# A change to a kernel

A Trainium2 kernel in Tile. Each change is traced through the code before it is run; then its result is given, and at the end why.

## The inputs

The reference program's inputs, by name, type and shape:

~~~text
x: float32 [64, 256, 256]
adj: float32 [256, 256]
L0_gnn_W1: float32 [512, 256]
L0_gnn_b1: float32 [256]
L0_gnn_W2: float32 [256, 1]
L0_gnn_b2: float32 [1]
L0_gnn_Wa: float32 [256, 256]
L0_gnn_ba: float32 [256]
L0_gnn_Wm: float32 [256, 256]
L0_gnn_bm: float32 [256]
L0_gnn_beta1: float32 []
L0_gnn_beta2: float32 []
L0_gnn_beta3: float32 []
L1_gnn_W1: float32 [512, 256]
L1_gnn_b1: float32 [256]
L1_gnn_W2: float32 [256, 1]
L1_gnn_b2: float32 [1]
L1_gnn_Wa: float32 [256, 256]
L1_gnn_ba: float32 [256]
L1_gnn_Wm: float32 [256, 256]
L1_gnn_bm: float32 [256]
L1_gnn_beta1: float32 []
L1_gnn_beta2: float32 []
L1_gnn_beta3: float32 []
L2_gnn_W1: float32 [256, 256]
L2_gnn_W2: float32 [256]
L2_gnn_b2: float32 [1]
L2_gnn_bias2: float32 [256]
L3_gnn_W1: float32 [512, 256]
L3_gnn_b1: float32 [256]
L3_gnn_W2: float32 [256, 1]
L3_gnn_b2: float32 [1]
L3_gnn_Wa: float32 [256, 256]
L3_gnn_ba: float32 [256]
L3_gnn_Wm: float32 [256, 256]
L3_gnn_bm: float32 [256]
L3_gnn_beta1: float32 []
L3_gnn_beta2: float32 []
L3_gnn_beta3: float32 []
~~~

## The kernel

This version passes the check below. Parts that the changes do not touch are left out, as marked.

~~~python
from contextlib import ExitStack, nullcontext
import concourse.bass as bass
import concourse.tile as tile
from concourse import mybir
from concourse.masks import make_identity
from concourse._compat import with_exitstack
FP = mybir.dt.float32
FR = mybir.dt.float32r
I32 = mybir.dt.int32
AF = mybir.ActivationFunctionType
ALU = mybir.AluOpType
AX = mybir.AxisListType
P = 128
B, N, D = 64, 256, 256
GNN = ("L0_gnn_", "L1_gnn_", "L3_gnn_")
LAST = GNN[2]
LEFT = 64
REST, DIAGONAL, BLOCKS = 0, 1, 5
EARLY = slice(0, BLOCKS + 16)
LATE = slice(BLOCKS + 16, BLOCKS + 32)
FETCHED = [(0, 0, 0), (1, 0, 0), (0, 1, 0), (1, 1, 1), (0, 1, 2), (1, 1, 3)]
MADE = [(k, m, i) for m in range(2) for k in range(2) for i in range(4) if (k, m, i) not in FETCHED]
V_FIRST = (2, 3)
FETCHES = [
    [(0, 0), (1, 0), (0, 1), (1, 1), (2, 0), (3, 0)],
    [(-1, 0), (2, 1), (3, 1), (-1, 1), (4, 0), (5, 0), (4, 1), (5, 1)],
]
PLAN = {
    (GNN[0], "a"): "MLOLLLTTFFLLLOTLFTTRLNFTTLLTNTFLEMLTLTFWLTW",
    (GNN[0], "b"): "LOLLLFTTLFLLTTOLLTTLRWLTNELFLFTTMFLMNFWTTLT",
    (GNN[1], "a"): "LTLOLLTOLLFLFMLLTLTLLLLLRWTTTLETLLTLTLLLLLFLFLMLTLFWLFLTL",
    (GNN[1], "b"): "LOLLTLTOLLLMLFLLLTLFTLLLRWTTLEFLLLTTLLLFLLLLLTTWLMLLFLFTT",
    (LAST, "a"): "LLLOMTLFOFTLLNNTTNNNRTTFTNLTTTNNEWNTFMFFWT",
    (LAST, "b"): "LLMFLTFTLOTTOLRTTNTWNFTNTTEFNNNMNFTTWLNLNF",
    None: "WWMMOOLLLLLLLLTTTTTTFFRETTTTFFFF",
}
VEC = {}
for _l in GNN:
    for _n in ("b1", "W2", "ba", "bm"):
        VEC[_l + _n] = len(VEC)
VEC["L2_gnn_W2"] = len(VEC)
SCA = {}
for _l in GNN:
    for _n in ("b2", "beta1", "beta2", "beta3"):
        SCA[_l + _n] = len(SCA)
SCA["L2_gnn_b2"] = len(SCA)
def blk(c):
    return slice(c * P, (c + 1) * P)
def quarter(q):
    return slice(q * 64, (q + 1) * 64)
class Noting:
    def __init__(self, engine):
        self.engine = engine
    def __getattr__(self, op):
        def issue(*a, **k):
            self.last = getattr(self.engine, op)(*a, **k)
            return self.last
        return issue
class Scratch:
    def __init__(self, *free):
        self.free = [[t, 0, size] for t, size in free]
    def tile(self, shape, dtype, name):
        n = 1
        for x in shape[1:]:
            n *= x
        it = next(x for x in self.free if x[1] + n <= x[2])
        t = it[0][0 : shape[0], it[1] : it[1] + n]
        it[1] += n
        return t if len(shape) == 2 else t.rearrange("p (x y) -> p x y", y=shape[2])
@with_exitstack
def adj_seq_kernel(ctx: ExitStack, tc: tile.TileContext, a: dict, out: bass.AP):
    nc = tc.nc
    tensor, vector, scalar = Noting(nc.tensor), Noting(nc.vector), Noting(nc.scalar)
    mm = tensor.matmul
    def behind(engine):
        return tc.issue_after(engine.last.ins)
    def soon():
        return tc.high_priority(offset=1000)
    const = ctx.enter_context(tc.tile_pool(name="const", bufs=1))
    ident = const.tile([P, P], FP, name="ident")
    make_identity(nc, ident)
    adj = const.tile([P, 2, N], FP, name="adj")
    nc.sync.dma_start(out=adj, in_=a["adj"].rearrange("(c p) v -> p c v", p=P))
    vecs = const.tile([P, len(VEC), 2], FP, name="vecs")
    nc.scalar.dma_start(out=vecs, in_=a["vecs"])
    scas = const.tile([P, len(SCA)], FP, name="scas")
    nc.scalar.dma_start(out=scas, in_=a["scas"].partition_broadcast(P))
    def row(name, source):
        t = const.tile([P, D], FP, name=name)
        nc.scalar.dma_start(out=t, in_=source.partition_broadcast(P))
        return t
    def vec(name, c):
        return vecs[:, VEC[name], c : c + 1]
    def sca(name):
        return scas[:, SCA[name] : SCA[name] + 1]
    w1, wa, wm, b1row, w2row, zbias = {}, {}, {}, {}, {}, {}
    def pre_weights(l):
        w1[l] = const.tile([P, 2, 2, D], FP, name=l + "w1")
        for k in range(2):
            nc.sync.dma_start(
                out=w1[l][:, :, k, :], in_=a[l + "W1"][k * D : k * D + D].rearrange("(c p) e -> p c e", p=P)
            )
        b1row[l] = row(l + "b1row", a["rows"][VEC[l + "b1"]])
        w2row[l] = row(l + "w2row", a["rows"][VEC[l + "W2"]])
    def z_weights(l):
        for kept, n, beta in ((wm, "Wm", "beta3"), (wa, "Wa", "beta2")):
            kept[l] = const.tile([P, 2, D], FP, name=l + n)
            nc.sync.dma_start(out=kept[l], in_=a[l + n].rearrange("(c p) e -> p c e", p=P))
            scalar.mul(kept[l], kept[l], sca(l + beta))
        zbias[l] = const.tile([P, 2], FP, name=l + "zbias")
        zb = const.tile([P, 2], FP, name=l + "zb")
        vector.tensor_scalar(zb, vecs[:, VEC[l + "ba"], :], sca(l + "beta2"), None, ALU.mult)
        vector.scalar_tensor_tensor(
            zbias[l], vecs[:, VEC[l + "bm"], :], sca(l + "beta3"), zb, ALU.mult, ALU.add
        )
    pre_weights(GNN[0])
    halfb2 = {}
    for l in GNN:
        halfb2[l] = const.tile([P, 1], FP, name=l + "halfb2")
        vector.tensor_scalar(halfb2[l], sca(l + "b2"), 0.5, None, ALU.mult)
    ones = const.tile([P, P], FP, name="ones")
    nc.gpsimd.memset(ones, 1.0)
    halves = (slice(0, 64), slice(64, P))
    def counts(keep, pool, pc):
        mask = pool.tile([P, 2, N], FP, name="mask")
# ... lines 126 to 130 left out
        upto = pool.tile([P, 8, 64], FP, name="upto")
        flat = mask.rearrange("p m v -> p (m v)")
        vector.tensor_tensor_scan(upto.rearrange("p s v -> p (s v)"), flat, flat, 0.0, ALU.add, ALU.bypass)
        past = pool.tile([P, 8], FP, name="past")
        vector.memset(past, 0.0)
        vector.tensor_copy(past[:, 1:8], upto[:, 0:7, 63])
        deg = pool.tile([P, 8], FP, name="deg")
        vector.tensor_tensor(deg, upto[:, :, 63], past, ALU.subtract)
        lower = pool.tile([P, P], FP, name="lower")
        same = pool.tile([P, P], FP, name="same")
        other = pool.tile([P, P], FP, name="other")
# ... lines 142 to 151 left out
        mm(out=t[:, 0:8], lhsT=lower, rhs=deg, start=True, stop=True)
        mm(out=t[:, 8:16], lhsT=same, rhs=deg, start=True, stop=True)
        first = keep.tile([P, 8], FP, name="first")
        vector.tensor_copy(first, t[:, 0:8])
        last = keep.tile([P, 8], FP, name="last")
        vector.tensor_tensor(last, first, deg, ALU.add)
        over = pool.tile([P, 8], FP, name="over")
        vector.tensor_scalar(over, t[:, 8:16], -128.0, 0.0, ALU.add, ALU.max)
        begin = keep.tile([P, 9], FP, name="begin")
# ... lines 161 to 163 left out
        mm(out=t[:, 0:1], lhsT=other, rhs=begin[:, 8:9], start=True, stop=True)
        vector.tensor_scalar(begin, begin, t[:, 0:1], None, ALU.add)
        number = keep.tile([P, 8, 64], FP, name="number")
        shift = pool.tile([P, 8], FP, name="shift")
# ... lines 168 to 171 left out
    many = const.tile([1, 1], I32, name="many")
    with tc.tile_pool(name="pc", bufs=2, space=bass.MemoryType.PSUM) as pc, tc.tile_pool(name="cnt", bufs=1) as cnt:
        numbers = counts(const, cnt, lambda: pc.tile([P, 16], FP, tag="pc", name="pc"))
        end = pc.tile([1, 1], FP, name="end")
        mm(out=end, lhsT=ident[:, P - 1 : P], rhs=numbers[2][:, 8:9], start=True, stop=True)
# ... lines 177 to 180 left out
    zbrow = const.tile([P, D], FP, name="zbrow")
    bias2 = const.tile([P, D], FP, name="bias2")
    w2q = const.tile([P, 2, D + 1], FP, name="w2q")
    def attention_weights(one, psum):
        nc.scalar.dma_start(out=bias2, in_=a["L2_gnn_bias2"].partition_broadcast(P))
        nc.sync.dma_start(out=w2q[:, :, 0:D], in_=a["L2_gnn_W1T"].rearrange("(c p) e -> p c e", p=P))
        w2n = one.tile([P, 2, D], FP, tag="own", name="w2n")
        nc.sync.dma_start(out=w2n, in_=a["L2_gnn_W1"].rearrange("(c p) e -> p c e", p=P))
        t = psum().rearrange("p a b -> p (a b)")
        for m in range(2):
            for c in range(2):
                mm(out=t[:, m : m + 1], lhsT=w2n[:, c, blk(m)], rhs=vec("L2_gnn_W2", c), start=c == 0, stop=c == 1)
        vector.tensor_copy(w2q[:, :, D], t[:, 0:2])
    def last_bias(one):
        bmrow = one.tile([P, D], FP, tag="hb", name="bmrow")
        nc.scalar.dma_start(out=zbrow, in_=a["rows"][VEC[LAST + "ba"]].partition_broadcast(P))
        nc.scalar.dma_start(out=bmrow, in_=a["rows"][VEC[LAST + "bm"]].partition_broadcast(P))
        vector.tensor_scalar(zbrow, zbrow, sca(LAST + "beta2"), None, ALU.mult)
        vector.scalar_tensor_tensor(zbrow, bmrow, sca(LAST + "beta3"), zbrow, ALU.mult, ALU.add)
    def other_weights(one, psum):
        for l in GNN:
            z_weights(l)
            if l != GNN[0]:
                pre_weights(l)
            if l == GNN[1]:
                attention_weights(one, psum)
        last_bias(one)
    def open_pools(stack):
        pool = lambda name, bufs, **k: stack.enter_context(tc.tile_pool(name=name, bufs=bufs, **k))
        k = dict(fm=pool("fm", 2), wk=pool("wk", 2), one=pool("one", 1))
        k["ps"] = pool("ps", 4, space=bass.MemoryType.PSUM)
        k["ga"] = pool("ga", 4, space=bass.MemoryType.PSUM)
        return k
    def stages(pools):
        fm, wk, one, ps, ga = (pools[k] for k in ("fm", "wk", "one", "ps", "ga"))
        feats = [one.tile([P, 2, D + 2], FP, name=f"f{g}") for g in range(2)]
        for f in feats:
            nc.gpsimd.memset(f[:, :, D + 1 : D + 2], 1.0)
        def psum():
            return ps.tile([P, 2, 256], FP, tag="ps", name="ps")
        def product(o, lhs, rhs):
            for m in range(2):
                for c in range(2):
                    mm(out=o[:, m, :], lhsT=lhs[:, c, blk(m)], rhs=rhs[:, c, :], start=c == 0, stop=c == 1)
        def flip(o, src):
            for m in range(2):
                for c in range(2):
                    tensor.transpose(o[:, m, blk(c)], src[:, c, blk(m)], ident)
        def hT_tile(st):
            return one.tile([P, 2, 2, N], FP, tag="hT" + st["side"], name="hT")
        def h_tile(st, g):
            return fm.tile([P, 2, D], FP, tag=f"h{g}" + st["side"], name=f"h{g}")
        def of_graph(x, b):
            return x[bass.ds(b, 1)].rearrange("b (p c d) -> (b p) c d", p=P, c=2)
        def load(st):
            st["h"] = []
            st["hT"] = hT_tile(st)
            nc.sync.dma_start(
                out=st["hT"],
                in_=a["xT"][bass.ds(st["b"], 2)].rearrange("b (q c g n) -> (b q) c g n", q=64, c=2, g=2),
            )
            for g in range(2):
                h = h_tile(st, g)
                nc.sync.dma_start(out=h, in_=of_graph(a["x"], st["b"] + g))
                st["h"].append(h)
        def mixed(st, pool):
            st["mT"] = mT = one.tile([P, 2, 2, N], FP, tag="mT" + st["side"], name="mT")
            for g in range(2):
                t = pool.tile([P, 2, 256], FP, tag=pool.name, name=pool.name)
                product(t, st["h"][g], adj)
                vector.tensor_tensor(mT[:, :, g, :], t, st["hT"][:, :, g, :], ALU.mult)
                yield
        def turned(st, l, pool):
            st["hwa"] = hwa = one.tile([P, 2, 2, D], FP, tag="hwa" + st["side"], name="hwa")
            hT = st["hT"]
            for m in range(2):
                t = pool.tile([P, 2, 256], FP, tag=pool.name, name=pool.name)
                for g in range(2):
                    for c in range(2):
                        mm(out=t[:, g, :], lhsT=hT[:, c, g, blk(m)], rhs=wa[l][:, c, :], start=c == 0, stop=c == 1)
                scalar.copy(hwa[:, m], t)
                yield
        def kept(st, l):
            hb = one.tile([P, 2, 2, N], FP, tag="hb", name="hb")
# ... lines 265 to 275 left out
        def begin(st, l):
            mT = st["mT"]
            st["hb"] = kept(st, l)
            st["z"] = []
            for i in range(2):
                if i == 1:
                    yield
                z = psum()
                if l == LAST:
                    for m in range(2):
                        for c in range(2):
                            mm(out=z[:, m, :], lhsT=mT[:, c, i, blk(m)], rhs=wm[l][:, c, :],
                               start=m == 0 and c == 0, stop=False, skip_group_check=True)
                else:
                    for c in range(2):
                        mm(out=z, lhsT=wm[l][:, c, blk(i)], rhs=mT[:, c], start=c == 0, stop=False,
                           skip_group_check=True)
                st["z"].append(z)
            yield
        def finish(st, l):
            sa, hwa, hb, zs = st["sa"], st["hwa"], st["hb"], st["z"]
            hT = None if l == LAST else hT_tile(st)
            for c in range(2):
                for i, z in enumerate(zs):
                    for j in range(2):
                        a_ = (sa[:, c, i, blk(j)], hwa[:, c, i, :]) if l == LAST else (hwa[:, c, j, blk(i)], sa[:, c, j, :])
                        mm(out=z[:, j, :], lhsT=a_[0], rhs=a_[1], start=False, stop=c == 1, skip_group_check=True)
                    if c == 1 and l != LAST:
                        vector.tensor_tensor(hT[:, i], hb[:, i], z, ALU.add)
                    elif c == 1:
                        o = h_tile(st, i)
                        vector.tensor_tensor(o, hb[:, i], z, ALU.add)
                        nc.sync.dma_start(out=of_graph(out, st["b"] + i), in_=o)
                    if c == 1:
                        yield
                if c == 0:
                    yield
            if l == LAST:
                return
            st["hT"] = hT
            st["h"] = []
            def turn(g):
                t = psum()
                flip(t, hT[:, :, g, :])
                h = h_tile(st, g)
                if l == GNN[1]:
                    vector.tensor_tensor(h, t, bias2.unsqueeze(1).to_broadcast([P, 2, D]), ALU.add)
                else:
                    scalar.copy(h, t)
                st["h"].append(h)
            if l == GNN[1]:
                for g in range(2):
                    turn(g)
                    yield
            else:
                st["turn"] = turn
        def attention(st):
# ... lines 333 to 335 left out
            logits = one.tile([P, 2, 2, N], FP, tag="mT" + st["side"], name="logits")
            rows = psum()
            def across(g):
                for m in range(2):
                    tensor.transpose(rows[:, g, blk(m)], e[g][:, m, 0:P], ident)
                for m in range(2):
                    scalar.activation(
                        logits[:, g, m, :], rows[:, g, :], AF.Identity, bias=e[g][:, m, 0:1]
                    )
            for g in range(2):
                e.append(one.tile([P, 2, N], FP, tag=f"e{g}", name=f"e{g}"))
                for m in range(2):
# ... lines 348 to 350 left out
                    vector.tensor_scalar(
                        e[g][:, m, 0:P], t[:, D : D + 1].to_broadcast([P, P]), sca("L2_gnn_b2"), None, ALU.add
                    )
                    scalar.copy(f[g][:, m, 0 : D + 1], t[:, 0 : D + 1])
                    yield
                    if (g, m) == (1, 0):
                        across(0)
            across(1)
            for g in range(2):
                top = one.tile([P, 2], FP, tag=f"top{g}", name="top")
                vector.scalar_tensor_tensor(e[g], logits[:, g], 0.01, logits[:, g], ALU.mult, ALU.max)
                for m in range(2):
                    vector.tensor_tensor_reduce(
# ... lines 364 to 366 left out
                for m in range(2):
                    scalar.activation(
                        e[g][:, m, :], logits[:, g, m, :], AF.Exp, bias=top[:, m : m + 1], scale=-1.0
                    )
                yield
            st["h"], st["hT"] = [], hT_tile(st)
            def flip_h(g):
                t = psum()
                flip(t, st["h"][g])
                scalar.copy(st["hT"][:, :, g, :], t)
            st["flip"] = flip_h
            for g in range(2):
                t = psum()
                flip(t, e[g])
                eT.append(logits[:, g])
                scalar.copy(eT[g], t)
                yield
                h = h_tile(st, g)
                for m in range(2):
                    t = psum().rearrange("p a b -> p (a b)")
                    for c in range(2):
                        mm(out=t[:, 0 : D + 2], lhsT=eT[g][:, c, blk(m)], rhs=f[g][:, c, :], start=c == 0, stop=c == 1)
                    r = one.tile([P, 1], FP, tag="r", name="r")
                    vector.reciprocal(r, t[:, D + 1 : D + 2])
                    vector.scalar_tensor_tensor(h[:, m, :], t[:, 0:D], r, hb[g][:, m, :], ALU.mult, ALU.add)
                    if (g, m) == (1, 0):
                        flip_h(0)
                    yield
                st["h"].append(h)
        return dict(
            psum=psum, product=product, load=load, mixed=mixed, turned=turned, begin=begin, finish=finish, attention=attention
        )
    def few(stack):
        pools = open_pools(stack)
        wk, one, ga = pools["wk"], pools["one"], pools["ga"]
        s = stages(pools)
        psum, mixed, turned, begin, finish, attention, load = (
            s[k] for k in ("psum", "mixed", "turned", "begin", "finish", "attention", "load")
        )
        gu = one.tile([P, 2, 8, 64], FP, name="gu")
        gva = one.tile([P, 2, 2, 4, 64], FP, name="gva")
        pick_u = one.tile([P, len(MADE), P], FR, name="pick_u")
        pick_v = one.tile([P, len(MADE), P], FR, name="pick_v")
        picko = one.tile([P, 4, P], FP, name="picko")
        guo = one.tile([P, 2, P], FR, name="guo")
        gvo = one.tile([P, N], FP, name="gvo")
        awo = one.tile([P, 1], FP, name="awo")
        ids_u = one.tile([P, len(FETCHED)], I32, name="ids_u")
        ids_v = one.tile([P, len(FETCHED)], I32, name="ids_v")
        left_u = one.tile([P, 1], I32, name="left_u")
        left_v = one.tile([P, 1], I32, name="left_v")
        tables = stack.enter_context(tc.tile_pool(name="tables", bufs=1, space=bass.MemoryType.DRAM))
        diag = one.tile([P, 2, P], FP, name="diag")
        for m in range(2):
            nc.gpsimd.affine_select(
                out=diag[:, m], in_=adj[:, m, blk(m)], compare_op=ALU.is_equal, fill=0.0, base=0, pattern=[[-1, P]],
                channel_multiplier=1,
            )
        nc.gpsimd.tensor_scalar(diag, diag, 0.5, None, ALU.mult)
        def edges():
            scratch = Scratch(*(
                (one.tile([P, n], FP, tag=tag, name="scratch"), n)
                for tag, n in (("fetchedb", len(FETCHED) * 2 * D), ("hwab", 4 * D), ("mTb", 4 * N))
            ))
            flat = lambda: psum().rearrange("p a b -> p (a b)")
            picks = one.tile([P, 2, 8, P], FP, tag="part0b", name="pick")
            pick = [picks[:, k] for k in range(2)]
            first, last, begin, number = numbers
            place = scratch.tile([P, P], FP, name="place")
            nc.gpsimd.iota(place, [[1, P]], base=0, channel_multiplier=0, allow_small_or_imprecise_dtypes=True)
            place1 = scratch.tile([P, P], FP, name="place1")
            nc.gpsimd.iota(place1, [[1, P]], base=1, channel_multiplier=0, allow_small_or_imprecise_dtypes=True)
            every = lambda t: t.unsqueeze(1).to_broadcast([P, 8, P])
            each = lambda t, n=P: t.unsqueeze(2).to_broadcast([P, 8, n])
            since = scratch.tile([P, 8, P], FP, name="since")
            until = scratch.tile([P, 8, P], FP, name="until")
            vector.tensor_tensor(since, every(place), each(first), ALU.is_ge)
            vector.tensor_tensor(until, every(place), each(last), ALU.is_lt)
            for k, h in enumerate(halves):
                vector.tensor_tensor(pick[k][h], since[h], until[h], ALU.mult)
            for m in range(2):
                t = psum().rearrange("p a (b e) -> p (a b) e", e=P)
                ms = slice(4 * m, 4 * m + 4)
                for i in range(4):
                    for k, h in enumerate(halves):
                        mm(out=t[halves[1 - k], i, :], lhsT=number[h, 4 * m + i, :], rhs=pick[k][h, 4 * m + i, :],
                           start=True, stop=True)
                for k in range(2):
                    o = halves[1 - k]
                    vector.tensor_tensor(
                        pick[k][o, ms], t[o], place1[o].unsqueeze(1).to_broadcast([64, 4, P]), ALU.is_equal
                    )
                for k in range(2):
                    here = [b[2] for b in MADE if b[:2] == (k, m)]
                    n = MADE.index((k, m, here[0]))
                    of = slice(4 * m + here[0], 4 * m + here[-1] + 1, here[1] - here[0])
                    for o in halves:
                        scalar.copy(pick_u[o, n : n + len(here)], pick[k][halves[k], of, :])
                        scalar.copy(pick_v[o, n : n + len(here)], pick[k][halves[1 - k], of, :])
            lo = scratch.tile([P, 8], FP, name="lo")
            hi = scratch.tile([P, 8], FP, name="hi")
            for t, x in ((lo, first), (hi, last)):
                vector.tensor_scalar(t, x, -128.0, 0.0, ALU.add, ALU.max)
                vector.tensor_tensor(t, t, begin[:, 0:8], ALU.add)
            for t, i in ((place, 0), (place1, 1)):
                nc.gpsimd.iota(
                    t, [[0, P // LEFT], [1, LEFT]], base=i, channel_multiplier=0, allow_small_or_imprecise_dtypes=True
                )
            vector.tensor_tensor(since, every(place), each(lo), ALU.is_ge)
            vector.tensor_tensor(until, every(place), each(hi), ALU.is_lt)
            vector.tensor_tensor(since, since, until, ALU.mult)
            for m in range(2):
                vector.tensor_tensor(picko[:, m, :], since[:, 4 * m, :], since[:, 4 * m + 1, :], ALU.add)
                for i in (2, 3):
                    vector.tensor_tensor(picko[:, m, :], picko[:, m, :], since[:, 4 * m + i, :], ALU.add)
            over = scratch.tile([P, 8, 64], FP, name="over")
            vector.tensor_scalar(over, number, 128.0, None, ALU.is_gt)
            vector.tensor_scalar(number, number, -128.0, None, ALU.add)
            vector.tensor_tensor(number, number, each(begin[:, 0:8], 64), ALU.add)
            vector.tensor_tensor(number, number, over, ALU.mult)
            t = flat()
            for i in range(4):
                for m in range(2):
                    mm(out=t[halves[i % 2], blk(i // 2)], lhsT=number[:, 4 * m + i, :], rhs=since[:, 4 * m + i, :],
                       start=m == 0, stop=m == 1)
            for m in range(2):
                vector.tensor_tensor(picko[:, 2 + m, :], t[:, blk(m)], place1, ALU.is_equal)
            v0 = scratch.tile([P, 4], FP, name="v0")
            nc.gpsimd.iota(v0, [[64, 4]], base=0, channel_multiplier=0, allow_small_or_imprecise_dtypes=True)
            for k, m in ((0, 0), (1, 0), (1, 1), (0, 1)):
                    h = halves[k]
                    ms = slice(4 * m, 4 * m + 4)
                    t = psum().rearrange("p a (b e) -> p (a b) e", e=P)
                    w = psum()[:, 0, :].rearrange("p (b v) -> p b v", v=64)
                    for i in range(4):
                        tensor.transpose(t[:, i, :], pick[k][:, 4 * m + i, :], ident)
                        mm(out=w[:, i, :], lhsT=pick[k][h, 4 * m + i, :], rhs=adj[h, m, quarter(i)], start=True, stop=True)
                    scalar.copy(gu[:, k, ms, :], t[:, :, h])
                    q = 4 * k + 2 * m
                    gv = until[:, q : q + 2, :].rearrange("p a (c v) -> p (a c) v", v=64)
                    scalar.copy(gv, t[:, :, halves[1 - k]])
                    vector.scalar_tensor_tensor(gva[:, m, k], gv, 0.5, w, ALU.mult, ALU.mult)
                    for f, b in enumerate(FETCHED):
                        if b[:2] != (k, m):
                            continue
                        i = slice(b[2], b[2] + 1)
                        for base, x, ids in ((P * m + 64 * k, gu[:, k, ms, :], ids_u), (None, gv, ids_v)):
                            y = since[:, 0, 0:64]
                            vector.tensor_tensor(y, x[:, b[2]], place[:, 0:64], ALU.mult)
                            r = scratch.tile([P, 1], FP, name="r")
                            vector.tensor_reduce(r, y, AX.X, ALU.add)
                            o = ids[:, f : f + 1]
                            if base is None:
                                vector.tensor_tensor(o, r, v0[:, i], ALU.add)
                            else:
                                vector.tensor_scalar(o, r, float(base), None, ALU.add)
            t = psum().rearrange("p a (b e) -> p (a b) e", e=P)
            w = flat()
            for m in range(4):
                tensor.transpose(t[:, m, :], picko[:, m, :], ident)
            for m in range(2):
                mm(out=w[:, 0:N], lhsT=picko[:, m, :], rhs=adj[:, m, :], start=m == 0, stop=m == 1)
            gu_ = scratch.tile([P, N], FP, name="gu_")
            scalar.copy(gu_, t[:, 0:2, :].rearrange("p a b -> p (a b)"))
            scalar.copy(guo.rearrange("p a b -> p (a b)"), gu_)
            scalar.copy(gvo, t[:, 2:4, :].rearrange("p a b -> p (a b)"))
            gw = scratch.tile([P, N], FP, name="gw")
            vector.scalar_tensor_tensor(gw, gvo, 0.5, w[:, 0:N], ALU.mult, ALU.mult)
            vector.tensor_reduce(awo, gw, AX.X, ALU.add)
            nodes, y = (since[:, 2 * i : 2 * i + 2, :].rearrange("p a b -> p (a b)") for i in (1, 2))
            nc.gpsimd.iota(nodes, [[1, N]], base=0, channel_multiplier=0, allow_small_or_imprecise_dtypes=True)
            for x, ids in ((gu_, left_u), (gvo, left_v)):
                vector.tensor_tensor(y, x, nodes, ALU.mult)
                r = scratch.tile([P, 1], FP, name="r")
                vector.tensor_reduce(r, y, AX.X, ALU.add)
                for g, h in enumerate(halves):
                    vector.tensor_scalar(ids[h], r[h], 2.0, float(g), ALU.mult, ALU.add)
        def before(st, l):
            hT = st["hT"]
            st["puv"] = puv = one.tile([P, 2, 2, 2, D], FP, tag="puv", name="puv")
            st["parts"] = parts = [one.tile([P, 2, 2, 2 * D], FR, tag=f"part{k}" + st["side"], name=f"part{k}") for k in range(2)]
            order = [(m, g) for m in range(2) for g in range(2)]
            if l == LAST:
                order = [(m, g) for g in range(2) for m in range(2)]
            st["tables"] = [
                tables.tile([N, 2 * D], FP, tag="table" + t + st["side"], name="table" + t) for t in "uv"
            ]
            st["fetches"] = []
            t = one.tile([P, len(FETCHED), 2, D], FP, tag="fetched" + st["side"], name="fetched")
            st["fetched"] = [t[:, f] for f in range(len(FETCHED))]
            st["left"] = one.tile([P, D], FP, tag="left" + st["side"], name="left")
            for m, g in order:
                if l == LAST and (m, g) == (1, 0):
                    st["flip"](1)
                t = psum()
                for c in range(2):
                    mm(out=t, lhsT=hT[:, c, g, blk(m)], rhs=w1[l][:, c], start=c == 0, stop=c == 1)
                scalar.copy(puv[:, m, 0, g, :], t[:, 0, :])
                vector.tensor_tensor(puv[:, m, 1, g, :], t[:, 1, :], b1row[l], ALU.add)
                if g == 1:
                    x = puv[:, m].rearrange("p w g d -> p (w g d)")
                    for w, rows in enumerate(st["tables"]):
                        nc.sync.dma_start(out=rows[blk(m)], in_=x[:, w * 2 * D : w * 2 * D + 2 * D])
                    st["fetches"] += FETCHES[m]
                    if numbered:
                        fetch(st)
                    yield
                    flat = [p[:, m].rearrange("p w d -> p (w d)") for p in parts]
                    rest = wk.tile([P, 4 * D], FR, tag="rest", name="rest")
                    scalar.copy(flat[0], x)
                    scalar.copy(flat[1][halves[0]], x[halves[1]])
                    yield
                    vector.tensor_tensor(rest, x, flat[0], ALU.subtract)
                    for k, h in enumerate(halves):
                        nc.sync.dma_start(out=flat[k][halves[1]].bitcast(FP), in_=rest[h].bitcast(FP))
                yield
        def scores(st, l):
            raw = wk.tile([P, LATE.stop], FP, tag="raw", name="raw")
            val = wk.tile([P, LATE.stop], FP, tag="val", name="val")
            rm = one.tile([P, 2, 8, 2, 64], FP, tag="rm", name="rm")
            ro = one.tile([P, 2, N], FR, tag="ro", name="ro")
            st["val"], st["rm"], st["ro"] = val, rm, ro
            puv, parts = st["puv"], st["parts"]
            fetch(st)
            def rated(t, i):
                junk = wk.tile([P, D], FP, tag="junk", name="junk")
                vector.scalar_tensor_tensor(
                    junk, t, 0.0, w2row[l], ALU.max, ALU.mult, accum_out=raw[:, i : i + 1]
                )
            def both(t, *cols):
                for g in range(2):
                    rated(t[:, g, :], cols[g])
            def tile_scores(t, k, m, i):
                col = BLOCKS + 16 * m + 4 * k + i
                both(t, col, col + 8)
            def rated_all(cols, m):
                scalar.activation(val[:, cols], raw[:, cols], AF.Tanh, bias=halfb2[l], scale=0.5)
                scalar.add(val[:, cols], val[:, cols], 1.0)
                if m == 0:
                    wt = wk.tile([P, 3], FP, tag="wt", name="wt")
                    wh = wk.tile([P, 1], FR, tag="wh", name="wh")
                    vector.tensor_tensor(wt[:, 0:1], val[:, REST : REST + 1], awo, ALU.mult)
                    vector.tensor_copy(wh, wt[:, 0:1])
                    vector.tensor_tensor(wt[:, 1:2], wt[:, 0:1], wh, ALU.subtract)
                    for g, h in enumerate(halves):
                        for part, o in enumerate((h, halves[1 - g])):
                            scalar.mul(ro[o, g], gvo[h], wt[h, part : part + 1])
                of = slice(BLOCKS + 16 * m, BLOCKS + 16 * m + 16)
                vector.tensor_tensor(
                    rm[:, m], gva[:, m].rearrange("p k i v -> p (k i) v").unsqueeze(2).to_broadcast([P, 8, 2, 64]),
                    val[:, of].rearrange("p (g x) -> p x g", g=2).unsqueeze(3).to_broadcast([P, 8, 2, 64]), ALU.mult
                )
            def made():
                for k, m, i in sorted(MADE, key=lambda b: (b[1], b[2], b[0])):
                    n = MADE.index((k, m, i))
                    t = ga.tile([P, 2, D], FP, tag="ga", name="ga")
                    mm(out=t, lhsT=pick_u[:, n, :], rhs=parts[k][:, m, 0], start=True, stop=False)
                    mm(out=t, lhsT=pick_v[:, n, :], rhs=parts[i % 2][:, i // 2, 1], start=False, stop=True)
                    tile_scores(t, k, m, i)
                    yield
            def got():
                for t, block in zip(st["fetched"], FETCHED):
                    tile_scores(t, *block)
                    yield
            def itself():
                for m in range(2):
                    x = puv[:, m].rearrange("p w g d -> p w (g d)")
                    own = one.tile([P, 2, D], FP, tag="own", name="own")
                    vector.tensor_tensor(own.rearrange("p g d -> p (g d)"), x[:, 0], x[:, 1], ALU.add)
                    both(own, DIAGONAL + 2 * m, DIAGONAL + 2 * m + 1)
                    yield
            def rest():
                rated(st["left"], REST)
                yield
            def early():
                rated_all(EARLY, 0)
                yield
            def late():
                rated_all(LATE, 1)
                yield
            return dict(
                T=made(), F=got(), O=itself(), R=rest(), E=early(), W=turned(st, l, ga), M=mixed(st, ga), Z=late()
            )
        def fetch(st):
            now, st["fetches"] = st["fetches"], []
            for f, x in now:
                y = 1 - x if f in V_FIRST else x
                rows, ids = st["tables"][y], (ids_u, ids_v)[y]
                if f < 0:
                    to, ids = st["left"], (left_u, left_v)[x]
                    rows = rows.rearrange("n (g d) -> (n g) d", g=2)
                else:
                    k, m, i = FETCHED[f]
                    to, ids = st["fetched"][f].rearrange("p g d -> p (g d)"), ids[:, f : f + 1]
                    if (m, i // 2)[y] == 0:
                        rows = rows[blk(0)]
                with tc.issue_after(fetches[-1]) if fetches else nullcontext():
                    this = nc.gpsimd.indirect_dma_start(
                        out=to, out_offset=None, in_=rows, in_offset=bass.IndirectOffsetOnAxis(ap=ids, axis=0),
                        compute_op=(ALU.bypass, ALU.add)[x],
                    )
                fetches.append(this.ins)
        def spread(st, m):
            rm, ro, val = st["rm"], st["ro"], st["val"]
            if m == 0:
                st["sa"] = one.tile([P, 2, 2, N], FP, tag="sa", name="sa")
            sa = st["sa"]
            t = psum()
            mm(out=t, lhsT=guo[:, m, :], rhs=ro, start=True, stop=False, skip_group_check=True)
            for i in range(4):
                for k, h in enumerate(halves):
                    mm(out=t[h, :, quarter(i)], lhsT=gu[:, k, 4 * m + i, :], rhs=rm[:, m, 4 * k + i],
                       start=False, stop=i == 3, skip_group_check=True)
            scalar.copy(sa[:, m, :, blk(1 - m)], t[:, :, blk(1 - m)])
            for g in range(2):
                c = DIAGONAL + 2 * m + g
                vector.scalar_tensor_tensor(
                    sa[:, m, g, blk(m)], diag[:, m], val[:, c : c + 1], t[:, g, blk(m)], ALU.mult, ALU.add
                )
        def after(st, l):
            yield from begin(st, l)
            for m in range(2):
                spread(st, m)
                yield
            yield from finish(st, l)
        def stream(side, starts):
            sts = [{"b": b, "side": side} for b in starts]
            load(sts[0])
            short = dict(L=before(sts[0], GNN[0]))
            kind = None
            for i, st in enumerate(sts):
                yield short, kind, (st, GNN[0])
                yield dict(L=steps(after(st, GNN[0]), before(st, GNN[1])), N=turns(st)), (GNN[0], side), (st, GNN[1])
                yield dict(L=steps(after(st, GNN[1]), attention(st), before(st, GNN[2]))), (GNN[1], side), (st, GNN[2])
                short, kind = dict(L=after(st, GNN[2])), None
                if i + 1 < len(sts):
                    load(sts[i + 1])
                    short, kind = dict(L=after(st, GNN[2]), N=before(sts[i + 1], GNN[0])), (LAST, side)
            yield short, None, None
        def turns(st):
            for g in range(2):
                st["turn"](g)
                yield
        def steps(*short):
            for g in short:
                yield from g
        def beside(heavy, light, kind):
            tasks = {**scores(*heavy), **light}
            for which in PLAN[kind]:
                next(tasks.get(which, None) or iter(()), None)
            for which in "LNTORFEWMZ":
                for _ in tasks.get(which, ()):
                    pass
        numbered, fetches = [], []
        one_, two = stream("a", range(0, B, 4)), stream("b", range(2, B, 4))
        a_, b_ = next(one_), next(two)
        for _ in steps(*a_[0].values()):
            pass
        edges()
        numbered.append(True)
        other_weights(one, psum)
        with tc.manual_schedule(engines={mybir.EngineType.PE, mybir.EngineType.DVE, mybir.EngineType.Activation}):
            while a_[2] is not None:
                beside(a_[2], b_[0], b_[1])
                a_ = next(one_)
                beside(b_[2], a_[0], a_[1])
                b_ = next(two)
            for _ in steps(*b_[0].values()):
                pass
    def many_edges(stack):
        pools = open_pools(stack)
        wk, ga = pools["wk"], pools["ga"]
        hidp = stack.enter_context(tc.tile_pool(name="hid", bufs=8))
        s = stages(pools)
        psum, product = s["psum"], s["product"]
        other_weights(pools["one"], psum)
        sel = {}
        for l in GNN:
            sel[l] = pools["one"].tile([P, 2, 63], FP, name=l + "sel")
# ... lines 746 to 748 left out
        def all_scores(st, l):
            st["sa"] = pools["one"].tile([P, 2, 2, N], FP, tag="sa", name="sa")
            for g in range(2):
# ... lines 752 to 754 left out
                pu = wk.tile([P, 2, N], FP, tag="pu", name="pu")
# ... lines 756 to 759 left out
                pv = wk.tile([P, 2, N], FP, tag="pv", name="pv")
                vector.tensor_copy(pv, t)
                acc = ga.tile([P, 2, N], FP, tag="ga", name="acc")
                n = 0
                for i in range(32):
                    for k in range(2):
                        for q in range(4):
                            r = 32 * q + i
                            hid = hidp.tile([P, 2, N], FP, tag="hid", name="hid")
# ... lines 769 to 777 left out
                x = wk.tile([P, 2, N], FP, tag="x", name="x")
                scalar.activation(x, acc, AF.Sigmoid, bias=sca(l + "b2"))
                vector.tensor_tensor(st["sa"][:, :, g, :], x, adj, ALU.mult)
# ... lines 781 to 805 left out
def kernel(**inputs):
# ... lines 807 to 822 left out
    for k, v in laid.items():
        v = np.ascontiguousarray(v)
        arrays[f"in_{k}_dram"] = v
        aps[k] = nc.dram_tensor(f"in_{k}_dram", v.shape, mybir.dt.from_np(v.dtype), kind="ExternalInput").ap()
    out = nc.dram_tensor("out_0_dram", (B, N * D), FP, kind="ExternalOutput").ap()
# ... lines 828 to 833 left out
~~~

## The check

Each version is built for the chip and then run in the instruction-level simulator with its race detector on. The run must end, and the outputs must be finite and agree with the reference within bounds. A version can fail by a data race, a semaphore race, a deadlock, NaN or inf, wrong values, a read of memory that it has not written, or a refusal by the build. The simulator fills memory that was never written with NaN and refuses most reads of bytes that still belong to an earlier tile. Tile gives a tile its slot at its first write; tiles of one tag take their slots in the order in which the code first writes them, while other ready work may be reordered; a deadlock over slots is found when the kernel is built.

## Change 1, to the kernel above

~~~diff
--- before.py
+++ after.py
@@ -18,13 +18,33 @@
 REST, DIAGONAL, BLOCKS = 0, 1, 5
 EARLY = slice(0, BLOCKS + 16)
 LATE = slice(BLOCKS + 16, BLOCKS + 32)
-FETCHED = [(0, 0, 0), (1, 0, 0), (0, 1, 0), (1, 1, 1), (0, 1, 2), (1, 1, 3)]
-MADE = [(k, m, i) for m in range(2) for k in range(2) for i in range(4) if (k, m, i) not in FETCHED]
-V_FIRST = (2, 3)
-FETCHES = [
-    [(0, 0), (1, 0), (0, 1), (1, 1), (2, 0), (3, 0)],
-    [(-1, 0), (2, 1), (3, 1), (-1, 1), (4, 0), (5, 0), (4, 1), (5, 1)],
-]
+ALL = [(k, m, i) for m in range(2) for k in range(2) for i in range(4)]
+FETCHED = {
+    GNN[0]: [(0, 0, 0), (1, 0, 0), (0, 1, 0), (1, 1, 1), (0, 1, 2), (1, 1, 3)],
+    GNN[1]: [(0, 0, 0), (1, 0, 0), (1, 0, 2), (0, 0, 3), (0, 1, 0), (1, 1, 1), (0, 1, 2), (1, 1, 3)],
+    LAST: [(0, 0, 0), (1, 0, 0), (0, 1, 0), (1, 1, 1), (0, 1, 2), (1, 1, 3)],
+}
+SOME = sorted({b for f in FETCHED.values() for b in f}, key=ALL.index)
+PICKED = [b for b in ALL if not all(b in f for f in FETCHED.values())]
+MOVED = {l: (0, 1) for l in GNN}
+ADDED = False
+def places(block):
+    k, m, i = block
+    return m, i // 2
+def fetches_of(l):
+    def part(b, x):
+        y = 1 - x if places(b)[0] > places(b)[1] else x
+        return b, x, y
+    first, then = [], [(None, 0, 0)]
+    for b in FETCHED[l]:
+        one = [part(b, x) for x in range(2)]
+        (first if min(places(b)) == 0 else then).append(one[0])
+        (first if max(places(b)) == 0 else then).append(one[1])
+    by = lambda p: p[1]
+    first.sort(key=by)
+    waiting = [p for p in then if p[0] and p[1] and min(places(p[0])) == 0]
+    last = sorted((p for p in then if p[0] and p not in waiting), key=by)
+    return [first, then[:1] + waiting + [(None, 1, 1)] + last]
 PLAN = {
     (GNN[0], "a"): "MLOLLLTTFFLLLOTLFTTRLNFTTLLTNTFLEMLTLTFWLTW",
     (GNN[0], "b"): "LOLLLFTTLFLLTTOLLTTLRWLTNELFLFTTMFLMNFWTTLT",
@@ -405,14 +425,13 @@
         )
         gu = one.tile([P, 2, 8, 64], FP, name="gu")
         gva = one.tile([P, 2, 2, 4, 64], FP, name="gva")
-        pick_u = one.tile([P, len(MADE), P], FR, name="pick_u")
-        pick_v = one.tile([P, len(MADE), P], FR, name="pick_v")
-        picko = one.tile([P, 4, P], FP, name="picko")
+        pick_u = one.tile([P, len(PICKED), P], FR, name="pick_u")
+        pick_v = one.tile([P, len(PICKED), P], FR, name="pick_v")
         guo = one.tile([P, 2, P], FR, name="guo")
         gvo = one.tile([P, N], FP, name="gvo")
         awo = one.tile([P, 1], FP, name="awo")
-        ids_u = one.tile([P, len(FETCHED)], I32, name="ids_u")
-        ids_v = one.tile([P, len(FETCHED)], I32, name="ids_v")
+        ids_u = one.tile([P, len(SOME)], I32, name="ids_u")
+        ids_v = one.tile([P, len(SOME)], I32, name="ids_v")
         left_u = one.tile([P, 1], I32, name="left_u")
         left_v = one.tile([P, 1], I32, name="left_v")
         tables = stack.enter_context(tc.tile_pool(name="tables", bufs=1, space=bass.MemoryType.DRAM))
@@ -423,10 +442,11 @@
                 channel_multiplier=1,
             )
         nc.gpsimd.tensor_scalar(diag, diag, 0.5, None, ALU.mult)
+        most = max(len(f) for f in FETCHED.values())
         def edges():
             scratch = Scratch(*(
                 (one.tile([P, n], FP, tag=tag, name="scratch"), n)
-                for tag, n in (("fetchedb", len(FETCHED) * 2 * D), ("hwab", 4 * D), ("mTb", 4 * N))
+                for tag, n in (("fetchedb", most * 2 * D), ("hwab", 4 * D), ("mTb", 4 * N))
             ))
             flat = lambda: psum().rearrange("p a b -> p (a b)")
             picks = one.tile([P, 2, 8, P], FP, tag="part0b", name="pick")
@@ -457,12 +477,12 @@
                         pick[k][o, ms], t[o], place1[o].unsqueeze(1).to_broadcast([64, 4, P]), ALU.is_equal
                     )
                 for k in range(2):
-                    here = [b[2] for b in MADE if b[:2] == (k, m)]
-                    n = MADE.index((k, m, here[0]))
-                    of = slice(4 * m + here[0], 4 * m + here[-1] + 1, here[1] - here[0])
-                    for o in halves:
-                        scalar.copy(pick_u[o, n : n + len(here)], pick[k][halves[k], of, :])
-                        scalar.copy(pick_v[o, n : n + len(here)], pick[k][halves[1 - k], of, :])
+                    for n, b in enumerate(PICKED):
+                        if b[:2] == (k, m):
+                            for o in halves:
+                                scalar.copy(pick_u[o, n], pick[k][halves[k], 4 * m + b[2], :])
+                                scalar.copy(pick_v[o, n], pick[k][halves[1 - k], 4 * m + b[2], :])
+            picko = scratch.tile([P, 4, P], FP, name="picko")
             lo = scratch.tile([P, 8], FP, name="lo")
             hi = scratch.tile([P, 8], FP, name="hi")
             for t, x in ((lo, first), (hi, last)):
@@ -506,7 +526,7 @@
                     gv = until[:, q : q + 2, :].rearrange("p a (c v) -> p (a c) v", v=64)
                     scalar.copy(gv, t[:, :, halves[1 - k]])
                     vector.scalar_tensor_tensor(gva[:, m, k], gv, 0.5, w, ALU.mult, ALU.mult)
-                    for f, b in enumerate(FETCHED):
+                    for f, b in enumerate(SOME):
                         if b[:2] != (k, m):
                             continue
                         i = slice(b[2], b[2] + 1)
@@ -552,8 +572,8 @@
                 tables.tile([N, 2 * D], FP, tag="table" + t + st["side"], name="table" + t) for t in "uv"
             ]
             st["fetches"] = []
-            t = one.tile([P, len(FETCHED), 2, D], FP, tag="fetched" + st["side"], name="fetched")
-            st["fetched"] = [t[:, f] for f in range(len(FETCHED))]
+            t = one.tile([P, most, 2, D], FP, tag="fetched" + st["side"], name="fetched")
+            st["fetched"] = {b: t[:, f] for f, b in enumerate(FETCHED[l])}
             st["left"] = one.tile([P, D], FP, tag="left" + st["side"], name="left")
             for m, g in order:
                 if l == LAST and (m, g) == (1, 0):
@@ -567,18 +587,25 @@
                     x = puv[:, m].rearrange("p w g d -> p (w g d)")
                     for w, rows in enumerate(st["tables"]):
                         nc.sync.dma_start(out=rows[blk(m)], in_=x[:, w * 2 * D : w * 2 * D + 2 * D])
-                    st["fetches"] += FETCHES[m]
+                    st["fetches"] += fetches_of(l)[m]
                     if numbered:
                         fetch(st)
                     yield
                     flat = [p[:, m].rearrange("p w d -> p (w d)") for p in parts]
-                    rest = wk.tile([P, 4 * D], FR, tag="rest", name="rest")
-                    scalar.copy(flat[0], x)
-                    scalar.copy(flat[1][halves[0]], x[halves[1]])
-                    yield
-                    vector.tensor_tensor(rest, x, flat[0], ALU.subtract)
-                    for k, h in enumerate(halves):
-                        nc.sync.dma_start(out=flat[k][halves[1]].bitcast(FP), in_=rest[h].bitcast(FP))
+                    if m in MOVED[l]:
+                        rest = wk.tile([P, 4 * D], FR, tag="rest", name="rest")
+                        scalar.copy(flat[0], x)
+                        scalar.copy(flat[1][halves[0]], x[halves[1]])
+                        yield
+                        vector.tensor_tensor(rest, x, flat[0], ALU.subtract)
+                        for k, h in enumerate(halves):
+                            nc.sync.dma_start(out=flat[k][halves[1]].bitcast(FP), in_=rest[h].bitcast(FP))
+                    else:
+                        for k, h in enumerate(halves):
+                            scalar.copy(flat[k][h], x[h])
+                        yield
+                        for k, h in enumerate(halves):
+                            vector.tensor_tensor(flat[k][halves[1 - k]], x[h], flat[k][h], ALU.subtract)
                 yield
         def scores(st, l):
             raw = wk.tile([P, LATE.stop], FP, tag="raw", name="raw")
@@ -617,16 +644,16 @@
                     val[:, of].rearrange("p (g x) -> p x g", g=2).unsqueeze(3).to_broadcast([P, 8, 2, 64]), ALU.mult
                 )
             def made():
-                for k, m, i in sorted(MADE, key=lambda b: (b[1], b[2], b[0])):
-                    n = MADE.index((k, m, i))
+                for k, m, i in sorted((b for b in ALL if b not in FETCHED[l]), key=lambda b: (b[1], b[2], b[0])):
+                    n = PICKED.index((k, m, i))
                     t = ga.tile([P, 2, D], FP, tag="ga", name="ga")
                     mm(out=t, lhsT=pick_u[:, n, :], rhs=parts[k][:, m, 0], start=True, stop=False)
                     mm(out=t, lhsT=pick_v[:, n, :], rhs=parts[i % 2][:, i // 2, 1], start=False, stop=True)
                     tile_scores(t, k, m, i)
                     yield
             def got():
-                for t, block in zip(st["fetched"], FETCHED):
-                    tile_scores(t, *block)
+                for block in FETCHED[l]:
+                    tile_scores(st["fetched"][block], *block)
                     yield
             def itself():
                 for m in range(2):
@@ -649,16 +676,15 @@
             )
         def fetch(st):
             now, st["fetches"] = st["fetches"], []
-            for f, x in now:
-                y = 1 - x if f in V_FIRST else x
+            for block, x, y in now:
                 rows, ids = st["tables"][y], (ids_u, ids_v)[y]
-                if f < 0:
+                if block is None:
                     to, ids = st["left"], (left_u, left_v)[x]
                     rows = rows.rearrange("n (g d) -> (n g) d", g=2)
                 else:
-                    k, m, i = FETCHED[f]
-                    to, ids = st["fetched"][f].rearrange("p g d -> p (g d)"), ids[:, f : f + 1]
-                    if (m, i // 2)[y] == 0:
+                    f = SOME.index(block)
+                    to, ids = st["fetched"][block].rearrange("p g d -> p (g d)"), ids[:, f : f + 1]
+                    if places(block)[y] == 0:
                         rows = rows[blk(0)]
                 with tc.issue_after(fetches[-1]) if fetches else nullcontext():
                     this = nc.gpsimd.indirect_dma_start(
@@ -666,28 +692,27 @@
                         compute_op=(ALU.bypass, ALU.add)[x],
                     )
                 fetches.append(this.ins)
-        def spread(st, m):
+        def spread(st):
             rm, ro, val = st["rm"], st["ro"], st["val"]
-            if m == 0:
-                st["sa"] = one.tile([P, 2, 2, N], FP, tag="sa", name="sa")
-            sa = st["sa"]
-            t = psum()
-            mm(out=t, lhsT=guo[:, m, :], rhs=ro, start=True, stop=False, skip_group_check=True)
-            for i in range(4):
-                for k, h in enumerate(halves):
-                    mm(out=t[h, :, quarter(i)], lhsT=gu[:, k, 4 * m + i, :], rhs=rm[:, m, 4 * k + i],
-                       start=False, stop=i == 3, skip_group_check=True)
-            scalar.copy(sa[:, m, :, blk(1 - m)], t[:, :, blk(1 - m)])
-            for g in range(2):
-                c = DIAGONAL + 2 * m + g
-                vector.scalar_tensor_tensor(
-                    sa[:, m, g, blk(m)], diag[:, m], val[:, c : c + 1], t[:, g, blk(m)], ALU.mult, ALU.add
-                )
+            sa = st["sa"] = one.tile([P, 2, 2, N], FP, tag="sa", name="sa")
+            t = [psum() for _ in range(2)]
+            for m in range(2):
+                for i in range(4):
+                    for k, h in enumerate(halves):
+                        mm(out=t[m][h, :, quarter(i)], lhsT=gu[:, k, 4 * m + i, :], rhs=rm[:, m, 4 * k + i],
+                           start=i == 0, stop=False, skip_group_check=True)
+            for m in range(2):
+                mm(out=t[m], lhsT=guo[:, m, :], rhs=ro, start=False, stop=True, skip_group_check=True)
+                scalar.copy(sa[:, m, :, blk(1 - m)], t[m][:, :, blk(1 - m)])
+                for g in range(2):
+                    c = DIAGONAL + 2 * m + g
+                    vector.scalar_tensor_tensor(
+                        sa[:, m, g, blk(m)], diag[:, m], val[:, c : c + 1], t[m][:, g, blk(m)], ALU.mult, ALU.add
+                    )
         def after(st, l):
             yield from begin(st, l)
-            for m in range(2):
-                spread(st, m)
-                yield
+            spread(st)
+            yield
             yield from finish(st, l)
         def stream(side, starts):
             sts = [{"b": b, "side": side} for b in starts]
~~~

### Trace

1. The diff, hunk by hunk.
- Constants: `FETCHED` becomes per layer (6, 8, 6 blocks). New are `ALL`, `SOME`, `PICKED`, `MOVED`, `ADDED`, `places` and `fetches_of`. `PLAN` is unchanged.
- `few`: `pick_u`/`pick_v` are sized by `PICKED` and `ids_u`/`ids_v` by `SOME`. `picko` leaves pool `one`.
- `edges`: the scratch on tag `fetchedb` is `most * 2 * D`. The pick copies go one block at a time. `picko` comes from scratch. The ids loop runs over `SOME`.
- `before`: the `fetched` tile becomes `[P, most, 2, D]`, `fetches_of(l)[m]` is used, and an `else` branch is added.
- `scores`: `made` and `got` are per layer.
- `fetch`: takes triples `(block, x, y)`.
- `spread`: both `m` in one call, two `ps` tiles, new start flags, and the `guo` matmul comes last.
- `after`: one yield instead of two.

2. The sets. `SOME` is the union, 8 blocks, equal to the GNN[1] list. `PICKED` is `ALL` less the 6 blocks common to all layers, so 10 blocks, the old `len(MADE)`. For GNN[1], `made` runs 8 blocks, all in `PICKED`. `MOVED[l]` holds 0 and 1, so the `else` branch is never traced. `ADDED` is unused.

3. `fetches_of(GNN[0])` by hand. Places are (0,0), (0,0), (1,0), (1,0), (1,1), (1,1). `first` holds the x=0 parts of blocks 0 to 3, with y=1 for the (1,0) blocks, then the x=1 parts of blocks 0 and 1. `then` holds left 0, the waiting parts of blocks 2 and 3, left 1, then blocks 4 and 5 with bypass before add. For GNN[1], blocks (1,0,2) and (0,0,3) have places (0,1). Their u part (y=0, `rows[blk(0)]`) is in `first`, and their v part follows the m=1 table write. The ids `64 * i + r` for i=2,3 lie in 128..255 of the full table. Every block gets bypass, then add.

4. Scratch fit, in floats, with areas 4096, 1024 and 1024. `place`, `place1`, `since` and `until` take 2304. `picko` brings it to 2816, `lo` and `hi` to 2832, `over` to 3344, `v0` to 3348. Sixteen `r` reach 3364, `gu_` and `gw` reach 3876, and two more `r` reach 3878. All of it fits in 4096. `picko[:, 0..1]` and `picko[:, 2..3]` are written before the transposes read them.

5. SBUF in `few`, in KiB per partition.
- `const`: ident 0.5, adj 2, w1 12, b1row and w2row 6, wm and wa 12, ones 0.5, number 2, zbrow and bias2 2, w2q about 2, small tiles about 0.6. About 39.6.
- `fm`: 4 tags × 2 × 2 = 16.
- `wk`: rest 8, junk 2, small 0.7. About 10.7.
- `one`: feats 4.1, hT 8, mT 8, hwa 8, hb 4, e 4, gu 4, gva 4, picks 10, guo, gvo and diag 3, own 2, puv 8, parts 32, fetched 32, left 2, rm 8, ro 2, sa 4, small 0.3. About 147.4.

The total is about 213.7 after the change. Before, it is 213.7 − 8 + 2 = 207.7, which sits at the figure of about 208 usable that the Trainium skill, "SBUF — State Buffer", gives after the descriptor scratch.

6. The passing total lies within 5 KiB of that limit, so the change is counted in bytes. The `fetched` tags for sides a and b each grow from 6·512·4 = 12288 to 8·512·4 = 16384, which is +8192. `picko` frees 2048, and the ids grow by at most 16 before padding. The net is about +6144. The terms of step 5 are rechecked as follows.
- `parts` is `[P, 2, 2, 2 * D]`, 2048 elements × 4 = 8192 bytes, over 4 tags, 32768.
- `puv` is 2048 × 4 = 8192.
- `rm` is 2·8·2·64 × 4 = 8192.
- `rest` is 1024 × 4 × 2 bufs = 8192.

Small tiles round up. The old total is near 212,700 bytes of about 208 KiB and the new one near 218,800, about 5.8 KiB over. The lines of `counts`, `kept` and `attention` that are left out can only add tiles. How `kernel` sets the usable size is left out. Against 208 KiB the pools do not fit.

7. `spread` accumulation. At i=0, k=0 the matmul starts with `start=True` on partitions 0..63, which clears quadrants 0 and 1 of the bank. At k=1 it clears quadrants 2 and 3, and the halves are independent. For i=1..3 the matmuls hit disjoint columns with clear bits and overwrite. The `guo` matmul covers all 512 columns with the bits set and adds. The Trainium skill, "PSUM — Partial Sum Buffer", states this per-quadrant zero region. The sums match the old ones.

8. PSUM slots. `begin` holds two `z` tiles and `spread` takes two more, so all 4 of `ps` are taken within one step. Both `t` are freed by the copies in that same step. The tasks of `scores` use `ga`. `N` turns run in their own steps after `finish`. No cycle appears from these lines.

9. The unchanged `PLAN` against the new counts. Here `heavy` for kind (GNN[0], "a") must be identified. `beside(b_[2], a_[0], a_[1])` pairs light (GNN[0], "a") with the previous heavy of b, which is GNN[0]. Then `beside(a_[2], b_[0], b_[1])` pairs heavy a GNN[1] with kind (GNN[0], "b").

That plan reads `LOLLLFTTLFLLTTOLLTTLRWLTNELF...`. Before `E` it has two F and seven T.
- `got` for GNN[1] has four m=0 blocks first: (0,0,0), (1,0,0), (1,0,2), (0,0,3).
- After two F, blocks (1,0,2) and (0,0,3) are unscored. Their columns are 5+4+2 = 11 with 19, and 5+3 = 8 with 16, all inside `EARLY` (0..20).
- `rated_all(EARLY, 0)` therefore reads `raw[:, 8]`, 11, 16 and 19 before any write.

In the passing code these blocks are among the six m=0 made tiles, which the seven T cover. The plan also has six F in all, and the other two run in the drain ahead of `Z`, so `LATE` is complete.

10. The other side. Heavy b GNN[1] runs with kind (GNN[1], "a"), `LTLOLLTOLLFLFMLLTLTLLLLLRWTTTLE`, which also has only two F before `E`. The same columns are unwritten there. `raw` is a `wk` tile with 2 bufs. The first GNN[1] use is the third allocation, so its slot earlier held the `raw` of side a GNN[0]. The read hits bytes that still belong to an earlier tile.

11. One less `L` step shifts the light work earlier by one step. `turn` is set at the end of `finish`, so it is ready earlier and no later than the first `N`.

12. Weighing. Two faults are found. The stale read of `raw` in step 9 is certain on every schedule, but it needs a built kernel. The SBUF count in steps 5 and 6 puts the passing version right at the 208 KiB limit, and the change adds 6 KiB. That fault would be met first, at build time. It rests on a hand total and on a limit that the left-out lines might set otherwise. The close match of the old total with the limit supports it. The forecast is a refusal for lack of SBUF space, with the stale read next if the pools do fit.

Verdict before the run: the build refuses it (chance of passing: 3 in 100).

### Result

The version was refused by the build.

~~~text
ValueError: Not enough space for pool "one" with 147.3125 kb per partition, max_allocated=0 in MemoryType.SB. There was 141.4375 kb per partition left
  Pool allocated at kernel.py:229
  line 854, in kernel: adj_seq_kernel(tc, aps, out)
~~~

## Trying a fix

Steps 5 and 6 found this: pool "one" asks for 147.3125 kb where 141.4375 are left, 5.875 short. The message's `max_allocated=0` adds nothing. Taking the printed `else` branch drops `rest`, 2 × 4096 bytes of `wk`. Step 9's early `E` is mended too, with `O` placements.

~~~diff
--- before.py
+++ after.py
@@ -27,5 +27,5 @@
 SOME = sorted({b for f in FETCHED.values() for b in f}, key=ALL.index)
 PICKED = [b for b in ALL if not all(b in f for f in FETCHED.values())]
-MOVED = {l: (0, 1) for l in GNN}
+MOVED = {l: () for l in GNN}
 ADDED = False
 def places(block):
@@ -47,7 +47,7 @@
     return [first, then[:1] + waiting + [(None, 1, 1)] + last]
 PLAN = {
-    (GNN[0], "a"): "MLOLLLTTFFLLLOTLFTTRLNFTTLLTNTFLEMLTLTFWLTW",
-    (GNN[0], "b"): "LOLLLFTTLFLLTTOLLTTLRWLTNELFLFTTMFLMNFWTTLT",
-    (GNN[1], "a"): "LTLOLLTOLLFLFMLLTLTLLLLLRWTTTLETLLTLTLLLLLFLFLMLTLFWLFLTL",
+    (GNN[0], "a"): "MLOLLLTTFFLLOLTLFTTRLNFTTLLTNTFLEMLTLTFWLTW",
+    (GNN[0], "b"): "LOLLLFTTLFLOLTTLLFFLRWLTNELFLFTTMFLMNFWTTLT",
+    (GNN[1], "a"): "LTLOLLTOLLFLFMLLTLTLLLLLRWFTFLETLLTLTLLLLLFLFLMLTLFWLFLTL",
     (GNN[1], "b"): "LOLLTLTOLLLMLFLLLTLFTLLLRWTTLEFLLLTTLLLFLLLLLTTWLMLLFLFTT",
     (LAST, "a"): "LLLOMTLFOFTLLNNTTNNNRTTFTNLTTTNNEWNTFMFFWT",
~~~

Without `rest`, about 149.4 kb are left for 147.3125. Both plans that run with a heavy GNN[1] now reach `E` after four F and five T. The merged `spread` makes the seventh `L` write the shared `puv`, so the second `O` now comes after six. The risk lies in the untried branch, whose copies and subtractions keep the same values in swapped halves for `parts[1]`, under picks repeated on both halves, and in orders on left-out lines. Chance of passing: 82 in 100.

The patched version passed the check.

The run confirms that the pools fit and that the check passes with all eight `GNN[1]` fetches kept; the patched version was not run on a chip. The patch cures the space fault and gives up the `rest` path with its DMAs, for two subtractions on 64 partitions each on the Vector engine. It does not isolate the `PLAN` edits; the limit of six `L` before the second `O` concerns only the two `GNN[0]` plans. A shorter `GNN[1]` list would also save space.

## Why change 1 failed

The build decides the case: a pool must fit in the SBUF space left per partition when it is placed. The pool's growth is net: each of the two `fetched` tags gains 4096 bytes, and `picko` gives back 2048. Before the change the six-block tile kept `one` at about 141.3125, some 128 bytes inside the limit.

A second rule concerns program order. `rated_all(EARLY, 0)` reads columns 0 to 20 of `raw`, so `R`, both `O` and every m=0 block, fetched or made, must be scored before `E`.

A third concerns `puv`, one slot shared by both sides. With one yield fewer in `after`, the seventh `L` of the `GNN[0]` plans enters `before` and writes the new `puv`. The old plans placed the second `O`, which still reads the other side's `puv`, after that `L`. Both rest on the code; no run showed either.

On a chip. The build refuses this version, so no program exists and nothing reaches a chip.

The trace in hindsight. The forecast of a refusal for lack of SBUF space was right. Step 6 decided it, on the totals of step 5.

The totals were estimates. Step 5 gave `one` as about 147.4 against the message's 147.3125. Step 6 left about 290 bytes spare in the old version, where the message implies about 128. Its excess of about 5,800 bytes is 5.7 KiB, not the 5.8 it wrote. Both totals rested on left-out lines and on the 208 KiB figure of the Trainium skill; the message settles that the limit binds about there.

The stale read of steps 9 and 10 recounts correctly, but no run showed it. Step 11 followed only `turn` when the light work moved one `L` earlier, and did not look at the shared `puv`. The patched version keeps the merged `spread`, and its passing run agrees with the sums of step 7 and with the slots of step 8.

To carry over. When a change sizes a tile by a maximum over layers, as `most` does, count the growth once for every tag that carries it, times that tag's `bufs`. Subtract what the change frees, and compare the net with the SBUF space left per partition, summed over all pools open at once. When it also changes how many steps a task takes or how many blocks it scores, recount every plan string that drives it.
